# A change to a kernel

A Trainium2 kernel in raw Bass. Each change is traced through the code before it is run; then its result is given, and at the end why.

## The inputs

From the reference program:

~~~python
kernel_name = 'mk_gnn_resnorm_d4_gnn_r32_ee6f84'
~~~

The reference program's inputs, by name, type and shape:

~~~text
x: float32 [2048, 64]
src: int32 [65536]
dst: int32 [65536]
edge_attr_16: float32 [65536, 16]
L0_gnn_Wq: float32 [64, 64]
L0_gnn_bq: float32 [64]
L0_gnn_Wk: float32 [64, 64]
L0_gnn_bk: float32 [64]
L0_gnn_Wv: float32 [64, 64]
L0_gnn_bv: float32 [64]
L0_gnn_Wo: float32 [64, 64]
L0_gnn_bo: float32 [64]
L0_gnn_pos_enc: float32 [125, 4, 16]
L1_gnn_W_l: float32 [64, 64]
L1_gnn_b_l: float32 [64]
L1_gnn_W_r: float32 [64, 64]
L1_gnn_b_r: float32 [64]
L1_gnn_W_e: float32 [64, 16]
L1_gnn_att: float32 [1, 8, 8]
L1_gnn_bias: float32 [64]
L1_gnn_gamma: float32 [64]
L1_gnn_beta: float32 [64]
L2_gnn_W1: float32 [128, 128]
L2_gnn_b1: float32 [128]
L2_gnn_W2: float32 [128, 64]
L2_gnn_b2: float32 [64]
L3_gnn_w_neigh: float32 [64, 64]
L3_gnn_w_self: float32 [64, 64]
L3_gnn_b_self: float32 [64]
~~~

## The kernel

This version passes the check below. Parts that the changes do not touch are left out, as marked.

~~~python
import math
import concourse.bass as bass
from concourse import mybir
from contextlib import ExitStack
F32 = mybir.dt.float32
BF16 = mybir.dt.bfloat16
F16 = mybir.dt.float16
I32 = mybir.dt.int32
ALU = mybir.AluOpType
ACT = mybir.ActivationFunctionType
AX = mybir.AxisListType
N = 2048
E = 65536
C = 64
P = 128
NB = N // P
# ... lines 17 to 26 left out
KVOL = 125
NI = -(-N // KVOL)
H0, D0 = 4, 16
H1, D1 = 8, 8
ED = 16
HID = 128
NG = P // H1
KG = NPAIR // NG
TL = KG * P
EXT = KG // 2
# ... lines 37 to 43 stand in the diff
GS = 4
FAR = G - 1
IDW = 2 * P + EC
TWICE = GS - 1
SUMW = C + H1 + 1
W8 = 8
QA = E // P + N // W8
# ... lines 51 to 57 left out
NAB = 8
AB = N // NAB
PAIRS = NB // 2
TAIL = N - NB * KVOL
LEFT = P - KVOL
QN = 512
LAST_PLACE = (NAB - 1) * NB * AB + (RING // PW - 1) * PW * W8
def build(nc, io, out):
    ctx = ExitStack()
    with ctx:
# ... lines 68 to 70 left out
        def S(name):
            if name not in sems:
                sems[name] = ctx.enter_context(nc.semaphore(name))
            return sems[name]
        xl_dram = nc.dram_tensor("xl_table", (N, C), F32, kind="Internal").ap()
        a_dram = nc.dram_tensor("a_table", (N, HID), F32, kind="Internal").ap()
        x3_dram = nc.dram_tensor("x3_table", (N, C), F32, kind="Internal").ap()
# ... lines 78 to 80 left out
        ident = sb("ident", [P, P])
        ones = sb("ones", [P, P])
        ones_b = sb("ones_b", [P, P], BF16)
        zeros = sb("zeros", [1, 512], BF16)
# ... lines 85 to 89 left out
        headmask = sb("headmask", [P, P])
        hm = sb("hm", [P, C])
        wq = sb("wq", [C + 1, 2 * C])
        wo = sb("wo", [C, C])
        wlr = sb("wlr", [C + 1, 2 * C])
# ... lines 95 to 106 left out
        nrm = sb("nrm", [P, H0])
        xT = sb("xT", [C + 1, N])
        cnt = sb("cnt", [P, NB])
        rdeg = sb("rdeg", [P, NB])
        kvn = sb("kvn", [NI, 2 * C])
# ... lines 112 to 121 left out
        adj = sb("adj", [P, NB * N + (RING // PW - 1) * PW * W8])
        def carve(home, at, shape, dt=F32, parts=P):
            n = math.prod(shape)
            words = n if dt in (F32, I32) else n // 2
            assert at[0] + words <= home.shape[1], (at, words)
            v = home[0:parts, at[0]:at[0] + words]
            at[0] += words
            if dt != F32:
                v = v.bitcast(dt)
            names = [chr(97 + i) for i in range(len(shape))]
            if len(shape) > 1:
                v = v.rearrange(f"p ({' '.join(names)}) -> p {' '.join(names)}",
                                **{k: d for k, d in zip(names[1:], shape[1:])})
            return v
        at = [0]
# ... lines 137 to 141 left out
        nqT = carve(low, at, [N])
        at = [0]
# ... lines 144 to 148 left out
        at = [0]
# ... lines 150 to 153 left out
        adjB = adj[:, 0:NB * N].rearrange("p (k i n) -> p k i n", k=NAB, i=NB)
        at = [0]
        tab3 = carve(low, at, [3, NB * HID], BF16)
# ... lines 157 to 164 left out
        at = [0]
# ... lines 166 to 183 left out
        tab = brk[:, 0:NB * HID]
        sq = lg[:, 0:NB * HID]
        rows = keyT[:, 0:NB * HID]
        sumT = run[0:SUMW, 0:N]
        crow = xT[0:1, 0:12 * P].rearrange("p (k c) -> p k c", k=12)
        at = [0]
        aggT2 = carve(low, at, [N])
        rows2 = carve(low, at, [NB * HID])
        at = [4608]
        sq2 = carve(low, at, [NB * C])
        x3t = carve(low, at, [NB, C])
        at = [0]
# ... lines 196 to 220 left out
        more_p = carve(adj, at, [NPT])
        wkv = carve(adj, at, [2 * C])
        wraw = carve(adj, at, [4 * C])
        weraw = carve(adj, at, [G * ED])
# ... lines 225 to 231 stand in the diff
        flat = ps[:, :, :].rearrange("p a b -> p (a b)")
        acc = ps[:, 0:4, :].rearrange("p a b -> p (a b)")
        top = ps[:, 4:8, :].rearrange("p a b -> p (a b)")
        kv = [ps[:, 4 + s, :] for s in range(SLOTS)]
        ga = [ps[:, 6 + s, :] for s in range(SLOTS)]
        halves = ((0, P), (P, NT - P))
        def split(ap, width):
            return ap.rearrange("p (b c) -> p b c", c=width)
        def done(eng, name, m):
            if isinstance(m, int) and m < 0:
                return
            eng.wait_ge(S(name), m + 1)
# ... lines 244 to 255 left out
            def wait_next(name):
                seen[name] = seen.get(name, 0) + 1
                eng.wait_ge(S(name), seen[name])
# ... lines 259 to 264 left out
        @block.sync
        def _(sp):
            wait_next = counted(sp)
            def load(dst, src, name):
# ... lines 269 to 281 stand in the diff
                (wlr[C:C + 1, C:2 * C], io["L1_gnn_b_r"][None, :]),
                (wns[C:C + 1, C:2 * C], io["L3_gnn_b_self"][None, :]),
                (w1a[:, :], io["L2_gnn_W1"][0:C, :]), (w1b[0:C, :], io["L2_gnn_W1"][C:2 * C, :]),
                (w1b[C:C + 1, :], io["L2_gnn_b1"][None, :]), (w2[:, :], io["L2_gnn_W2"])]
# ... lines 286 to 292 stand in the diff
            load(ids_dram[0:P, :], idrow[0], "ids_out")
            load(ids_dram[P:NT, :], idrow[1][0:NT - P, :], "ids_out")
            for k in reversed(range(NAB)):
                if k:
                    done(sp, "adj_diff", NAB - 1 - k)
                else:
                    sp.wait_ge(S("adj_out"), NOA + 1)
                for r in range(LEFT):
# ... lines 301 to 307 stand in the diff
                load(idx[u][:, :], srcI[:, bass.ds(batch * GS * G, GS * G)], f"{layer}_idx{u}")
            def batches(body, after):
                def turn(t, following):
                    for u in range(NIX):
# ... lines 312 to 315 left out
                with sp.Fori(1, NQ // (NIX * GS) - 1) as t:
                    turn(t, after[0])
                turn(NQ // (NIX * GS) - 1, after[1])
            def landed(layer, s, i):
                sp.wait_ge(S(f"{layer}_rows{s}"), i * (16 * far(layer, s)) + 16 * far(layer, s))
                sp.nop(nofuse=True)
            attrs_dram = io["edge_attr_16"].rearrange("(u t p) k -> p u t k", p=P, t=DUO)
            def bring_attrs(q, s):
# ... lines 324 to 326 left out
                done(sp, "l1_tr", q - GS)
                sp.nop(nofuse=True)
                for u in range(UP):
                    load(split(atr[s % GS][:, u * DUO * ED:(u + 1) * DUO * ED], ED),
                         attrs_dram[:, bass.ds(duos[u], 1), :, :].rearrange("p o t k -> p (o t) k"),
                         f"l1_attr{s % GS}")
            def keep(q, s, i):
                landed("l1", s, i)
                done(sp, "l1_near", q)
                sp.nop(nofuse=True)
                load(spill_dram[:, bass.ds(q, 1), :].rearrange("p o c -> p (o c)"), g64[s], f"l1_spill{s}")
# ... lines 338 to 340 left out
            sp.wait_ge(S("adj_spill"), 16 * NAB)
# ... lines 342 to 344 left out
            for s in range(GS):
                sp.wait_ge(S(f"l1_spill{s}"), 16 * NQ // GS)
            for s in range(1, GS):
                sp.wait_ge(S(f"l1_attr{s}"), 16 * UP * NQ // GS + 16 * UP)
# ... lines 349 to 356 left out
            sp.wait_ge(S("a_out"), 16)
            sp.wait_ge(S("tables_made"), 2)
# ... lines 359 to 363 left out
            sp.wait_ge(S("agg_made"), 1)
# ... lines 365 to 369 left out
            sp.wait_ge(S("x3_out"), 16)
# ... lines 371 to 374 left out
            for name, n in (("result_out", 1), ("ids_out", 2), ("xl_out", 1), ("a_out", 1), ("x3_out", 1),
                            ("adj_spill", NAB)):
                sp.wait_ge(S(name), 16 * n)
        @block.gpsimd
        def _(pool):
# ... lines 380 to 382 left out
            pool.memset(ident[:, :], 0.0).then_inc(S("pool_set"), 1)
            pool.memset(gmask[:, :], 1.0).then_inc(S("pool_set"), 1)
            pool.wait_ge(S("pool_set"), 2)
            pool.affine_select(out=ident[:, :], in_=ident[:, :], compare_op=ALU.not_equal, fill=1.0, base=0,
                               pattern=[[-1, P]], channel_multiplier=1).then_inc(S("ident"), 1)
# ... lines 388 to 392 left out
            pool.memset(headmask[:, :], 1.0).then_inc(S("pool_set"), 1)
# ... lines 394 to 398 left out
            pool.affine_select(out=split(headmask[:, :], D0), in_=split(headmask[:, :], D0), compare_op=ALU.is_ge, fill=0.0,
                               base=D0 - 1, pattern=[[D0, P // D0], [0, D0]], channel_multiplier=-1) \
                .then_inc(S("headmask"), 1)
            pool.memset(kk, 0.0).then_inc(S("kk_zero"), 1)
            def gather(layer, table, dst, used):
                def turn(t):
                    for u in range(NIX):
                        pool.wait_ge(S(f"{layer}_idx{u}"), 16 * t + 16)
                        for r in range(GS):
# ... lines 408 to 412 left out
                            for j in range(far(layer, r)):
                                pool.indirect_dma_start(dst(r, j), None, table[:, :],
# ... lines 415 to 430 left out
        def _(pe):
            wait_next = counted(pe)
            def transpose_nodes(src, width, made):
                for b in range(NB):
# ... lines 435 to 446 stand in the diff
                wait_next("sums_free")
                for k in range(4):
                    pe.matmul(ps[:, k, :], zeros[0:1, 0:P], zeros[0:1, :], start=True, stop=True,
                              skip_group_check=True)
# ... lines 451 to 455 left out
            def target(q, s, j, part, width, places, table, start, stop):
                return pe.matmul(ga[s % SLOTS][:, j * width:(j + 1) * width], ohT[s % SLOTS][:, j * P:(j + 1) * P],
                                 table[:, part, :][:, bass.ds(places[j // DUO], width)], start=start, stop=stop,
                                 skip_group_check=True)
            def take_near(layer, q, s, table, between=None):
# ... lines 461 to 464 left out
                for b in range(NB):
                    if layer == "l1" and b % (NB // CUTS) == 0:
                        done(pe, f"{layer}_ohS", CUTS * q + b // (NB // CUTS))
                    for part in range(3):
                        last = pe.matmul(kv[s % SLOTS][:, C:2 * C], ohS[s % SLOTS][:, b, :],
                                         table(part, b), start=b == 0 and part == 0,
                                         stop=b == NB - 1 and part == 2, skip_group_check=True)
# ... lines 472 to 475 left out
            def take_nearer(q, s, i, table):
                pe.wait_ge(S("l1_ohX"), i * CUTS + CUTS)
                pe.nop(nofuse=True)
                for b in range(NB):
                    for part in range(3):
                        last = pe.matmul(kv[s % SLOTS][:, 0:C], ohX[:, b, :], table(part, b),
                                         start=b == 0 and part == 0, stop=b == NB - 1 and part == 2,
                                         skip_group_check=True)
                last.then_inc(S("l1_near_ps"), 1)
            wait_next("begunA_made")
            for a, n in ((0, 512), (512, QA - 512)):
                for j in range(GA):
                    last = pe.matmul(flat[:, a:a + n], ones_b[:, :], begunA[:, j, a:a + n], start=j == 0,
                                     stop=j == GA - 1)
            last.then_inc(S("countA_ps"), 1)
            wait_next("begunB_made")
            for h in range(GA // DUO):
# ... lines 493 to 499 stand in the diff
                    pe.matmul(flat[:, 1024 + a:1024 + a + n], lo_b[:, e], selA[:, j, a:a + n], start=j == 0,
                              stop=j == GA - 1, skip_group_check=True)
                    pe.matmul(flat[:, 2048 + a:2048 + a + n], cc_b[:, e], selA[:, j, a:a + n], start=j == 0,
                              stop=False, skip_group_check=True)
                    pe.matmul(flat[:, 2048 + a:2048 + a + n], w_b[:, e], selA[:, j, a:a + n], start=False,
                              stop=False, skip_group_check=True)
                last = pe.matmul(flat[:, 2048 + a:2048 + a + n], ones_b[0:1, :], negw[0:1, a:a + n], start=False,
# ... lines 507 to 512 stand in the diff
                        j = h * DUO + k
# ... lines 514 to 520 stand in the diff
                    pe.transpose(ps[0:n, 6 + k, j * P:(j + 1) * P], split(dstC, G)[:, a:a + n, j], ident[:, :])
                pe.transpose(ps[0:n, k, 0:P], split(srcF, G)[:, a:a + n, FAR], ident[:, :])
# ... lines 523 to 549 stand in the diff
                pe.matmul(ps[:, 4 + k, :], ones[0:NI, :], spread_f[0:NI, k * 512:(k + 1) * 512], start=True, stop=True)
            pe.matmul(ps[:, 6, 0:C], ones[0:NI, :], spread_f[0:NI, NB * C:NI * C], start=True, stop=True)
            for p in range(PAIRS + 1):
# ... lines 553 to 558 stand in the diff
                    max_val=(RING - 1) * P,
                    skip_runtime_bounds_check_because="masked to the ring where the table is made")
                for u in range(AOPS):
                    done(pe, "adj_oh", i * AOPS + u)
                    done(pe, "adj_out", i * AOPS + u - 2)
                    for r in range(STA):
                        e, j = divmod(r, GA)
                        last = pe.matmul(flat[:, bass.ds(slots[u * STA + r], P)], ohA[u][:, 2 * e, :, j],
                                         ohA[u][:, 2 * e + 1, :, j], start=False, stop=True, skip_group_check=True)
                    last.then_inc(S("adj_sum"), 1)
            groups(pe, count_edges)
            def weigh(m, n, p, quarter):
                done(pe, "l0_prod", m - 4)
                o = ps[:, 4 + m % 4, :]
                if p == PAIRS:
                    pe.wait_ge(S(f"tail_in{quarter}"), 32 * LEFT)
                    pe.matmul(o[0:C, :], kkt, tail[:, quarter * QN:(quarter + 1) * QN], start=True, stop=True,
                              skip_group_check=True).then_inc(S("l0_g"), 1)
                    return
                for e in range(2):
                    last = pe.matmul(o, kk[:, 2 * p + e, :], adjB[:, 2 * quarter:2 * quarter + 2, 2 * p + e, :],
                                     start=e == 0, stop=e == 1, skip_group_check=True)
                last.then_inc(S("l0_g"), 1)
            def gather_values(m, n, p):
                parts = P if p < PAIRS else C
# ... lines 584 to 586 left out
                last = pe.matmul(ps[0:C, 2 + n % 2, :], vv[0:parts, p, :], prodT[m % SLOTS][0:parts, :], start=p == 0,
                                 stop=p == PAIRS, skip_group_check=True)
                last.then_inc(S("l0_v"), 1)
            def project0(n, quarter):
                done(pe, "aggT0_made", n)
                for b in range(4 * quarter, 4 * quarter + 4):
                    last = pe.matmul(acc[:, b * C:(b + 1) * C], aggT0[0:C, b * P:(b + 1) * P], wo[:, :], start=True,
                                     stop=True, skip_group_check=True)
                if n == 3:
# ... lines 596 to 604 stand in the diff
                    if n and p == 2:
                        project0(n - 1, quarter + 1)
            gather_values(m, 3, PAIRS)
# ... lines 608 to 614 stand in the diff
                pe.transpose(ps[0:G * ED, s % SLOTS, 0:P], atr[s][:, :], ident[:, :]).then_inc(S("l1_tr"), 1)
            def take1(q, s, i, places):
                xl = lambda part, b: tab3[:, part, b * P:b * P + C]
                done(pe, "l1_z", q - SLOTS)
                done(pe, "l1_atT", q)
                pe.matmul(ga[s % SLOTS][:, 0:G * C], atT[s % SLOTS][:, :], web[:, :, :].rearrange("p j c -> p (j c)"),
                          start=True, stop=False, skip_group_check=True)
                done(pe, "l1_ohT", q)
                def targets(b):
                    if b % 4 < 3:
                        last = target(q, s, b // 4, b % 4, C, places, tab3[:, :, C:NB * P], False, b == NB - 2)
# ... lines 626 to 630 left out
            known = {}
            def step1(q, s, i):
                if s % 2 == 0:
                    two = bring_places(q + 1, 2)
# ... lines 635 to 640 stand in the diff
            take1(0, 0, 0, bring_places(0, 1))
            steps(pe, step1)
            done(pe, "l1_near", NQ - 1)
            bank = 0
            for by_tile, made in ((brk, "l1_keys"), (run, "l1_logits")):
                wait_next(made)
                for k in range(0, KG, 4):
                    done(pe, "bank_out", bank - 8)
                    for j in range(min(4, KG - k)):
                        last = pe.transpose(ps[:, bank % 8, j * P:(j + 1) * P], by_tile[:, (k + j) * P:(k + j + 1) * P],
                                            ident[:, :])
# ... lines 652 to 655 left out
            for k in range(4):
                last = pe.matmul(ps[0:1, k, 0:P], ends[:, k:k + 1], ident[:, :], start=True, stop=True)
# ... lines 658 to 662 left out
            for n, k in enumerate(range(0, KG, 4)):
                done(pe, "ex_made", min(k + 3, KG - 1) // EXT)
                done(pe, "ex_out", n - 8)
                for j in range(min(4, KG - k)):
                    last = pe.transpose(ps[:, n % 8, j * P:(j + 1) * P], lgT[:, (k + j) * P:(k + j + 1) * P],
                                        ident[:, :])
# ... lines 669 to 697 left out
            def turn_near2(q, s):
                done(pe, "l2_near", q)
                pe.nop(nofuse=True)
                pe.transpose(kv[s % SLOTS][0:C, P:2 * P], near[s][:, :], ident[:, :]).then_inc(S("l2_near_tr"), 1)
            def project_near2(q, s):
                done(pe, "l2_nearT", q)
                pe.matmul(ga[s % SLOTS][:, FAR * HID:G * HID], atT[s % SLOTS][:, :], w1a[:, :], start=False, stop=True,
                          skip_group_check=True).then_inc(S("l2_ga"), 1)
# ... lines 706 to 745 left out
            for n, quarter in enumerate((1, 2, 3, 0)):
                if quarter:
                    pe.wait_ge(S("adj_in"), 16 * (NAB - 2))
# ... lines 749 to 751 left out
                for i in range(NB):
                    last = pe.matmul(ps[0:C, 4 + quarter, :], x3t[:, i, :], adjB[:, 2 * quarter:2 * quarter + 2, i, :],
                                     start=i == 0, stop=i == NB - 1, skip_group_check=True)
                last.then_inc(S("l3_sum"), 1)
            project(lambda b: acc[:, b * C:(b + 1) * C], xT, wns[:, C:2 * C], C)
            for n, quarter in enumerate((1, 2, 3, 0)):
                done(pe, "l3_aggT", n)
                for b in range(4 * quarter, 4 * quarter + 4):
                    last = pe.matmul(acc[:, NB * C + b * C:NB * C + (b + 1) * C], aggT2[0:C, b * P:(b + 1) * P],
                                     wns[0:C, 0:C], start=True, stop=True, skip_group_check=True)
            last.then_inc(S("proj_ps"), 1)
        @block.scalar
        def _(act):
            wait_next = counted(act)
            def copy_banks(dst, width, ready, made):
                for k in range(4):
                    wait_next(ready)
                    act.activation(dst[0:width, k * 512:(k + 1) * 512], ps[0:width, 4 + k, :], ACT.Copy) \
                        .then_inc(S(made), 1)
            def bring_ids(layer, q, s):
# ... lines 772 to 774 left out
                act.dma_start(idb[s % GS][:, 0:wide], ids_dram[bass.ds(q, 1), 0:wide].to_broadcast([P, wide])) \
                    .then_inc(S(f"{layer}_ids{s % GS}"), 16)
            def keep_near(layer, q, s, used, dst, cols):
                done(act, f"{layer}_near_ps", q)
                done(act, used, q - GS)
                act.activation(dst, kv[s % SLOTS][:, cols], ACT.Copy).then_inc(S(f"{layer}_near"), 1)
            AHEAD = GS - 1
# ... lines 782 to 794 stand in the diff
                rows_of = adj[:, bass.ds(dst, NB * AB)].rearrange("p (i n) -> p i n", n=AB)
                act.activation(rows_of[:, :, 0:PW * W8].rearrange("p i (w n) -> p w i n", n=W8),
                               flat[:, bass.ds(src, PW * P)].rearrange("p (w i n) -> p w i n", w=PW, n=W8), ACT.Copy) \
                    .then_inc(S("adj_out"), 1)
# ... lines 799 to 811 left out
            take_pair((RING // PW - 1) * PW * P, LAST_PLACE)
            for n, quarter in enumerate((3, 2, 1, 0)):
                done(act, "l0_v", (n + 1) * (PAIRS + 1) - 1)
                act.activation(aggT0[0:C, quarter * QN:(quarter + 1) * QN], ps[0:C, 2 + n % 2, :], ACT.Copy) \
# ... lines 816 to 821 stand in the diff
                bring_ids("l1", q, q)
            def attrs(q, s):
                done(act, "l1_tr", q)
                done(act, "l1_ga", q - SLOTS)
                act.activation(atT[s % SLOTS][:, :], ps[0:G * ED, s % SLOTS, 0:P], ACT.Copy).then_inc(S("l1_atT"), 1)
            def near1(q, s, i):
# ... lines 828 to 830 left out
                keep_near("l1", q, s, "l1_z", g64[s % GS][:, n * C:G * C], slice((n - FAR + 1) * C, 2 * C))
            def marks_T(q, s, i):
                act.wait_ge(S(f"l1_ids{s}"), i * 16 + 16)
                done(act, "l1_ohT", q - 1)
                act.activation(apart, idb[s][:, P:P + EC], ACT.Square, bias=minus_p[:, 0:1]) \
# ... lines 836 to 854 left out
            for dst in (keyT, lgT):
# ... lines 856 to 878 left out
            for k in range(4):
                act.activation(sumT[:, k * 512:(k + 1) * 512], ps[0:SUMW, k, :], ACT.Copy).then_inc(S("sumT_made"), 1)
# ... lines 881 to 911 left out
        def _(v):
            wait_next = counted(v)
            chain = [0]
            def link(ins):
                chain[0] += 1
                ins.then_inc(S("vector_chain"), 1)
                v.wait_ge(S("vector_chain"), chain[0])
# ... lines 919 to 966 left out
            link(v.tensor_single_scalar(f3, f3, WHOLE_NUMBERS, op=ALU.subtract))
            link(v.scalar_tensor_tensor(out=tmp_f, in0=f3, scalar=-float(NB), in1=k_f, op0=ALU.mult, op1=ALU.add))
            link(v.tensor_tensor(tmp_f, tmp_f, i_f, ALU.subtract))
# ... lines 970 to 972 left out
            link(v.scalar_tensor_tensor(out=f3, in0=f3, scalar=float(KVOL), in1=k_f, op0=ALU.add, op1=ALU.subtract))
# ... lines 974 to 976 left out
            link(v.tensor_scalar(tileA, flat[:, 0:QA], -1.0, None, ALU.add))
            for j in range(GA):
                v.tensor_scalar(selA[:, j, :], tileA, tiA[:, j:j + 1], None, ALU.is_equal)
            link(v.tensor_tensor(wrow[0:1, :], colA[0:1, :], tileA[0:1, :], ALU.subtract))
            link(v.tensor_single_scalar(negw[0:1, :], wrow[0:1, :], -256.0, op=ALU.mult))
            v.sem_inc(S("selA_made"), 1)
            wait_next("begunB_ps")
            link(v.tensor_scalar(cqb, flat[:, 3072:3072 + NUT], -1.0, None, ALU.add))
            for j in range(GA // DUO):
                v.tensor_scalar(selB[:, j, :], cqb, tiB[:, j:j + 1], None, ALU.is_equal)
            link(v.tensor_tensor(bqb, colA[:, 0:NUT], cqb, ALU.subtract))
            v.sem_inc(S("selB_made"), 1)
# ... lines 989 to 996 left out
            link(v.tensor_scalar(pair_i[0:1, :, :], pair_i[0:1, :, :], float(N // W8 // PW - 1), None, ALU.add))
            link(v.tensor_single_scalar(ring_i[0:1, :, :], pair_i[0:1, :, :], RING // PW - 1, op=ALU.bitwise_and))
            v.tensor_single_scalar(turns_of[:, :, 0, :], ring_i[0:1, :, :], float(PW * P), op=ALU.mult)
            link(v.tensor_single_scalar(pair_i[0:1, :, :], pair_i[0:1, :, :], N // W8 // PW - RING // PW,
                                        op=ALU.bitwise_and))
# ... lines 1002 to 1007 stand in the diff
                            ALU.max, ALU.min)
            wait_next("dstB_ps")
            def in_turn(at_):
                return flat[:, at_:at_ + 1024].rearrange("p (k u) -> p u k", k=DUO)[:, 0:NUT, :]
            link(v.tensor_copy(split(dstK[:, :], DUO), in_turn(3072)))
            link(v.tensor_tensor(split(dstL[:, :], DUO), split(dstK[:, :], DUO),
                                 bqb[:, :, None].to_broadcast([P, NUT, DUO]), ALU.subtract))
            link(v.tensor_scalar(dstC, dstL[:, :], -1.0, float(P), ALU.max, ALU.min))
            wait_next("srcB_ps")
            link(v.tensor_copy(split(srcF, DUO), in_turn(0)))
# ... lines 1018 to 1028 left out
            v.sem_inc(S("idrow_made"), 1)
            wait_next("wt_ps")
            v.tensor_copy(wlr[0:C, :], ps[0:C, 0, 0:2 * C])
            v.tensor_copy(wns[0:C, :], ps[0:C, 0, 2 * C:4 * C])
            v.wait_ge(S("gmask"), 1)
# ... lines 1034 to 1063 stand in the diff
            wait_next("kkv_ps")
            for e in range(2):
                v.tensor_tensor(kk[0:KVOL, e::2, e * C:(e + 1) * C],
                                split(top[0:KVOL, 0:NB * C], C)[:, e::2, :],
                                pos[0:KVOL, None, :].to_broadcast([KVOL, PAIRS, C]), ALU.add)
# ... lines 1069 to 1076 stand in the diff
                    ids = idsA[:, bass.ds((i * AOPS + u) * 2, 2), :, :].rearrange("p g f j -> p (g f) j")
                    v.tensor_tensor(ohA[u], ids[:, :, None, :].to_broadcast([P, 4, P, GA]),
                                    kcolA[:, None, :, :].to_broadcast([P, 4, P, GA]), ALU.is_equal) \
                        .then_inc(S("adj_oh"), 1)
            groups(v, edge_marks)
            def keep_counts(k, i, n):
                last = v.tensor_tensor(adjB[:, k, i:i + n, :], adjB[:, k, i:i + n, :], adjB[:, k - 1, i:i + n, :],
                                       ALU.subtract)
# ... lines 1085 to 1092 stand in the diff
                    parts = P if p < PAIRS else C
                    done(v, "l0_g", m)
# ... lines 1095 to 1100 stand in the diff
                            keep_counts(k, p % (PAIRS // 2) * 4, 4)
            def thirds(dst3, src, tmp):
                link(v.tensor_copy(dst3(0), src))
                link(v.tensor_tensor(tmp, src, dst3(0), ALU.subtract))
                link(v.tensor_copy(dst3(1), tmp))
                link(v.tensor_tensor(tmp, tmp, dst3(1), ALU.subtract))
                link(v.tensor_copy(dst3(2), tmp))
# ... lines 1108 to 1114 left out
            def onehot_S(layer, q, s, i, k):
# ... lines 1116 to 1119 left out
                part = slice(k * NB // CUTS, (k + 1) * NB // CUTS)
                v.tensor_tensor(ohS[s % SLOTS][:, part, :], ids[:, None, :].to_broadcast([P, NB // CUTS, P]),
                                node16[:, part, :], ALU.is_equal).then_inc(S(f"{layer}_ohS"), 1)
            def onehot_X(q, s, i, k):
# ... lines 1124 to 1127 left out
                part = slice(k * NB // CUTS, (k + 1) * NB // CUTS)
                v.tensor_tensor(ohX[:, part, :], ids[:, None, :].to_broadcast([P, NB // CUTS, P]),
                                node16[:, part, :], ALU.is_equal).then_inc(S("l1_ohX"), 1)
            def onehot(layer, q, bufs, s, a=0, n=G):
                if a == 0:
                    done(v, f"{layer}_sum", q - len(bufs))
                last = v.tensor_tensor(bufs[s % len(bufs)][:, a:a + n, :], col_f[:, None, 0:P].to_broadcast([P, n, P]),
                                       dstL[:, bass.ds(q * G + a, n)][:, :, None].to_broadcast([P, n, P]), ALU.is_equal)
                if a + n == G:
                    last.then_inc(S(f"{layer}_oh"), 1)
            def norm(dst, sq, gamma=None):
                link(v.reduce_sum(st1[:, :], h[:, :, :], AX.X))
                link(v.tensor_single_scalar(st1[:, :], st1[:, :], 1.0 / C, op=ALU.mult))
                link(v.tensor_tensor(h[:, :, :], h[:, :, :], per_row(st1), ALU.subtract))
                link(v.tensor_tensor(split(sq[:, 0:NB * C], C), h[:, :, :], h[:, :, :], ALU.mult))
                link(v.reduce_sum(st2[:, :], split(sq[:, 0:NB * C], C), AX.X))
                v.tensor_scalar(st2[:, :], st2[:, :], 1.0 / C, 1e-5, ALU.mult, ALU.add).then_inc(S("square_sum"), 1)
                wait_next("root")
                link(v.reciprocal(st3[:, :], st2[:, :]))
                if gamma is None:
                    v.tensor_tensor(dst, h[:, :, :], per_row(st3), ALU.mult).then_inc(S("x_made"), 1)
                    return
                link(v.tensor_tensor(h[:, :, :], h[:, :, :], per_row(st3), ALU.mult))
# ... lines 1151 to 1157 stand in the diff
                                        op0=ALU.mult, op1=ALU.add))
            norm(x[:, :, :], sq0)
            v.wait_ge(S("adj_spill"), 16 * NAB)
            for s in range(SLOTS):
# ... lines 1162 to 1170 stand in the diff
                v.reduce_sum(lg[:, bass.ds(q * G * H1, G * H1)], split(wgt[:, :], D1), AX.X).then_inc(S("l1_lg"), 1)
            def step1(q, s, i):
                late = {0: (0, 1), 1: (2, 3)}.get(s, ())
                def marks(k):
# ... lines 1175 to 1191 left out
                v.tensor_tensor(split(wgt[:, :], C), split(lky[:, :], C),
                                vecs[:, VATT:VATT + 1, :].to_broadcast([P, G, C]), ALU.mult) \
# ... lines 1194 to 1203 left out
            def by_group(t):
                return t.rearrange("p (g k) -> p g k", g=NG)[:, :, :, None].to_broadcast([P, NG, KG, H1])
# ... lines 1206 to 1258 left out
            for k in range(0, KG, EXT):
                part = slice(k * P, (k + EXT) * P)
                v.tensor_tensor(lgT[:, part], lgT[:, part], run[:, part], ALU.subtract).then_inc(S("shift_made"), 1)
            for s in range(SLOTS, GS):
                v.memset(pay1b[s][:, :, C + H1:SUMW], 1.0)
            v.sem_inc(S("sums_free"), 1)
# ... lines 1265 to 1291 left out
            wait_next("proj_ps")
            v.tensor_copy(rows[:, 0:NB * HID], acc).then_inc(S("a_made"), 1)
            wait_next("proj_ps")
            link(v.tensor_copy(tab, top))
            thirds(lambda k: tab3[:, k, :], tab, sq)
            v.sem_inc(S("sums_free"), 1)
# ... lines 1298 to 1300 left out
            v.sem_inc(S("tables_made"), 1)
# ... lines 1302 to 1321 left out
            v.tensor_copy(rows2, acc).then_inc(S("agg_made"), 1)
            link(v.tensor_tensor(h[:, :, :], over(vecs, VB2), per_row(cnt), ALU.mult))
            wait_next("proj_ps")
# ... lines 1325 to 1328 left out
            wait_next("proj_ps")
# ... lines 1330 to 1338 left out
def kernel(**inputs):
# ... lines 1340 to 1344 left out
    arrays, io = {}, {}
    for name in _INS:
        a = _np.ascontiguousarray(inputs[name])
        arrays[f"in_{name}_dram"] = a
        io[name] = nc.dram_tensor(f"in_{name}_dram", a.shape, _mybir.dt.from_np(a.dtype), kind="ExternalInput").ap()
# ... lines 1350 to 1353 left out
~~~

## The check

Each version is built for the chip and then run in the instruction-level simulator with its race detector on. The run must end, and the outputs must be finite and agree with the reference within bounds. A version can fail by a data race, a semaphore race, a deadlock, NaN or inf, wrong values, a read of memory that it has not written, or a refusal by the build. The simulator fills memory that was never written with NaN and refuses most reads of bytes that still belong to an earlier tile.

## Change 1, to the kernel above

~~~diff
--- before.py
+++ after.py
@@ -37,7 +37,8 @@
 NKB = -(-KG // 4)
 NIX = 2
 CUTS = 4
-NW = 28
+NW = 19
+NQW = 9
 WHOLE_NUMBERS = 1.5 * 2 ** 23
 BIG = 1e30
 SLOTS = 2
@@ -225,7 +226,8 @@
         pos = carve(adj, at, [C])
         sqs = carve(adj, at, [2 * C])
         sqT = carve(adj, at, [N])
-        nrmT = carve(adj, at, [N])
+        qn = carve(adj, at, [N])
+        nrmq = carve(adj, at, [NB * H0])
         pick = carve(adj, at, [NI + 1, C])
         spread_k = carve(adj, at, [NI, C])
         ps = ctx.enter_context(nc.psum_tensor("ps", [P, 8, 512], F32))
@@ -269,13 +271,15 @@
                 sp.dma_start(dst, src).then_inc(S(name), 16)
             load(dst_i, io["dst"].rearrange("(c e) -> c e", e=EC), "dst_in")
             load(src_i, io["src"].rearrange("(c e) -> c e", e=EC), "src_in")
-            load(x[:, :, :], io["x"].rearrange("(b p) c -> p b c", p=P), "w_in")
-            weights = [
+            load(x[:, :, :], io["x"].rearrange("(b p) c -> p b c", p=P), "x_in")
+            first_weights = [
                 (wq[0:C, 0:C], io["L0_gnn_Wq"]), (wq[0:C, C:2 * C], io["L0_gnn_Wq"]),
                 (wq[C:C + 1, 0:C], io["L0_gnn_bq"][None, :]), (wq[C:C + 1, C:2 * C], io["L0_gnn_bq"][None, :]),
                 (wkv[0:C, 0:C], io["L0_gnn_Wk"]), (wkv[0:C, C:2 * C], io["L0_gnn_Wv"]),
                 (wkv[C:C + 1, 0:C], io["L0_gnn_bk"][None, :]), (wkv[C:C + 1, C:2 * C], io["L0_gnn_bv"][None, :]),
-                (wo[:, :], io["L0_gnn_Wo"]), (pos[0:KVOL, :], io["L0_gnn_pos_enc"].rearrange("k h d -> k (h d)")),
+                (pos[0:KVOL, :], io["L0_gnn_pos_enc"].rearrange("k h d -> k (h d)"))]
+            weights = [
+                (wo[:, :], io["L0_gnn_Wo"]),
                 (wraw[0:C, 0:C], io["L1_gnn_W_l"]), (wraw[0:C, C:2 * C], io["L1_gnn_W_r"]),
                 (wraw[0:C, 2 * C:3 * C], io["L3_gnn_w_neigh"]), (wraw[0:C, 3 * C:4 * C], io["L3_gnn_w_self"]),
                 (split(weraw[0:C, :], ED), io["L1_gnn_W_e"][:, None, :].to_broadcast([C, G, ED])), (wlr[C:C + 1, 0:C], io["L1_gnn_b_l"][None, :]),
@@ -286,7 +290,9 @@
             spread = [io["L0_gnn_bo"], io["L1_gnn_att"].rearrange("a h c -> (a h c)"), io["L1_gnn_bias"],
                       io["L1_gnn_gamma"], io["L1_gnn_beta"], io["L2_gnn_b2"]]
             weights += [(vecs[:, i, :], v[None, :].to_broadcast([P, C])) for i, v in enumerate(spread)]
-            assert len(weights) == NW
+            assert len(first_weights) == NQW and len(weights) == NW
+            for dst, src in first_weights:
+                load(dst, src, "q_in")
             for dst, src in weights:
                 load(dst, src, "w_in")
             wait_next("idrow_made")
@@ -301,7 +307,7 @@
                     load(tail[r * NB:(r + 1) * NB, k * AB:(k + 1) * AB], adjB[KVOL + r:KVOL + r + 1, k, :, :],
                          f"tail_in{k // 2}")
                 load(adj_dram[k], adj[:, k * NB * AB:(k + 1) * NB * AB], "adj_spill")
-            wait_next("xl_made")
+            sp.wait_ge(S("xl_made"), 4)
             load(xl_dram.rearrange("(b p) c -> p b c", p=P), split(rows[:, 0:NB * C], C), "xl_out")
             wait_next("steps_made")
             def indices(layer, u, batch):
@@ -435,12 +441,14 @@
                     last = pe.transpose(top[0:width, b * P:(b + 1) * P], src(b), ident[:, :])
                     if b % 4 == 3:
                         last.then_inc(S(made), 1)
-            def project(dst, lhs, weight, width, name=None, ready=None, start=True, stop=True):
+            def project(dst, lhs, weight, width, name=None, ready=None, start=True, stop=True, bank_done=None):
                 for b in range(NB):
                     if ready and b % 4 == 0:
                         wait_next(ready)
                     last = pe.matmul(dst(b), lhs[:, b * P:(b + 1) * P], weight, start=start, stop=stop,
                                      skip_group_check=True)
+                    if bank_done and b % 4 == 3:
+                        last.then_inc(S(bank_done), 1)
                 if name:
                     last.then_inc(S(name), 1)
             def zero_sums():
@@ -493,7 +501,23 @@
                 last = pe.matmul(flat[:, 3072:3072 + NUT], ones_b[:, :], begunB[:, h, :], start=h == 0,
                                  stop=h == GA // DUO - 1)
             last.then_inc(S("begunB_ps"), 1)
+            wait_next("ident")
+            pe.wait_ge(S("x_in"), 16)
+            for b in range(NB):
+                last = pe.transpose(flat[0:C, 1024 + b * P:1024 + (b + 1) * P], x[:, b, :], ident[:, :])
+                if b % 4 == 3:
+                    last.then_inc(S("xT_ps"), 1)
+            pe.wait_ge(S("q_in"), 16 * NQW)
+            for b in range(NB):
+                if b % 4 == 0:
+                    wait_next("xT_made")
+                last = pe.matmul(flat[:, 1024 + b * P:1024 + (b + 1) * P], xT[:, b * P:(b + 1) * P], wq[:, :], start=True,
+                                 stop=True, skip_group_check=True)
+                if b % 4 == 3:
+                    last.then_inc(S("q_ps"), 1)
+            pe.matmul(ps[0:NI, 7, 0:2 * C], xT[:, 0:NI], wkv[0:C + 1, :], start=True, stop=True).then_inc(S("kv_ps"), 1)
             wait_next("selA_made")
+            pe.wait_ge(S("q_taken"), 4)
             for a, n in ((0, 512), (512, QA - 512)):
                 for j in range(GA):
                     e = slice(j * P, (j + 1) * P)
@@ -507,6 +531,7 @@
                                  stop=True, skip_group_check=True)
             last.then_inc(S("idsA_ps"), 1)
             wait_next("selB_made")
+            wait_next("kvn_taken")
             for made, at_, table in (("dstB_ps", 3072, dst_f), ("srcB_ps", 0, src_f)):
                 for k in range(DUO):
                     for h in range(GA // DUO):
@@ -514,7 +539,6 @@
                         last = pe.matmul(flat[:, at_ + k * 512:at_ + k * 512 + NUT], table[:, j * P:(j + 1) * P],
                                          selB[:, h, :], start=h == 0, stop=h == GA // DUO - 1)
                 last.then_inc(S(made), 1)
-            wait_next("ident")
             wait_next("steps_made")
             for k, (a, n) in enumerate(halves):
                 for j in range(G):
@@ -523,27 +547,12 @@
                 last = pe.transpose(ps[0:n, k, P:2 * P], split(srcF, G)[:, a:a + n, FAR - 1], ident[:, :])
             last.then_inc(S("idrow_ps"), 1)
             wait_next("idrow_made")
-            pe.wait_ge(S("w_in"), 16 * (NW + 1))
+            pe.wait_ge(S("w_in"), 16 * NW)
             for k in range(4):
                 pe.transpose(ps[0:C, 0, k * C:(k + 1) * C], wraw[0:C, k * C:(k + 1) * C], ident[0:C, 0:C])
             pe.matmul(ps[0:G * ED, 1, 0:C], weraw[0:C, :], ident[0:C, 0:C],
                       start=True, stop=True).then_inc(S("wt_ps"), 1)
-            transpose_nodes(lambda b: x[:, b, :], C, "xT_ps")
-            wait_next("wt_made")
-            for k in range(4):
-                wait_next("xT_made")
-                pe.matmul(ps[:, k, :], wq[:, :], xT[:, k * 512:(k + 1) * 512], start=True, stop=True) \
-                    .then_inc(S("qT_ps"), 1)
-            pe.matmul(ps[0:NI, 4, 0:2 * C], xT[:, 0:NI], wkv[0:C + 1, :], start=True, stop=True) \
-                .then_inc(S("kv_ps"), 1)
-            wait_next("kvn_taken")
-            pe.wait_ge(S("headmask"), 1)
-            for k in range(4):
-                wait_next("sqT_made")
-                last = pe.matmul(ps[:, 4 + k, :], headmask[:, :], sqT[:, k * 512:(k + 1) * 512], start=True, stop=True)
-            last.then_inc(S("ss_ps"), 1)
             wait_next("kvn_made")
-            pe.wait_ge(S("square_sum"), 3)
             spread_f = spread_k.rearrange("p i c -> p (i c)")
             pick_f = pick.rearrange("p i c -> p (i c)")
             for k in range(2):
@@ -553,6 +562,18 @@
                 o = ps[:, 7, p * C:(p + 1) * C] if p < PAIRS else ps[:, 6, C:2 * C]
                 last = pe.matmul(o, pick_f[0:NI, p * 2 * C:(p + 1) * 2 * C], kvn[:, C:2 * C], start=True, stop=True)
             last.then_inc(S("kkv_ps"), 1)
+            wait_next("wt_made")
+            wait_next("nq_made")
+            for b in range(NB):
+                last = pe.transpose(acc[:, b * P:(b + 1) * P], qn[:, b * P:(b + 1) * P], ident[:, :])
+                if b % 4 == 3:
+                    last.then_inc(S("nqT_ps"), 1)
+            pe.wait_ge(S("nqT_made"), 4)
+            wait_next("kk_made")
+            for k in range(8):
+                last = pe.matmul(ps[:, k, :], zeros[0:1, 0:P], zeros[0:1, :], start=True, stop=True,
+                                 skip_group_check=True)
+            last.then_inc(S("ps_zero"), 1)
             def count_edges(i):
                 _, slots = nc.values_load_multi_w_load_instructions(
                     slotE[0:1, bass.ds(i * TURN_A, TURN_A)], engines=(mybir.EngineType.PE,), min_val=0,
@@ -596,9 +617,14 @@
                     last.then_inc(S("proj_ps"), 1)
             pe.wait_ge(S("adj_out"), NOA + 1)
             for n, quarter in enumerate((3, 2, 1, 0)):
-                done(pe, "adj_diff", NAB - 1 - max(2 * quarter, 1))
+                if n:
+                    done(pe, "adj_diff", NAB - 1 - max(2 * quarter, 1))
                 for p in range(PAIRS + 1):
                     m = n * (PAIRS + 1) + p
+                    if n == 0 and p < PAIRS and p % 2 == 0:
+                        done(pe, "first_diff", p // 2)
+                    if n == 0 and p == PAIRS:
+                        done(pe, "adj_diff", 1)
                     weigh(m, n, p, quarter)
                     if m:
                         gather_values(m - 1, (m - 1) // (PAIRS + 1), (m - 1) % (PAIRS + 1))
@@ -608,7 +634,7 @@
             project0(3, 0)
             wait_next("x_made")
             transpose_nodes(lambda b: x[:, b, :], C, "xT_ps")
-            project(lambda b: acc[:, b * P:(b + 1) * P], xT, wlr[:, :], P, "proj_ps", "xT_made")
+            project(lambda b: acc[:, b * P:(b + 1) * P], xT, wlr[:, :], P, ready="xT_made", bank_done="xl_ps")
             def turn_attrs(q, s, i):
                 pe.wait_ge(S(f"l1_attr{s}"), i * (16 * UP) + 16 * UP)
                 pe.nop(nofuse=True)
@@ -635,6 +661,7 @@
                     known[0], known[1] = two[0:UP], two[UP:2 * UP]
                 turn_attrs(q + 2, (s + 2) % GS, i + (s + 2) // GS)
                 take1(q + 1, (s + 1) % GS, i, known[s % 2])
+            done(pe, "low_made", 3)
             wait_next("tables_made")
             for q in range(2):
                 turn_attrs(q, q, 0)
@@ -782,13 +809,20 @@
             def root(dst, src):
                 wait_next("square_sum")
                 act.activation(dst, src, ACT.Sqrt).then_inc(S("root"), 1)
-            copy_banks(xT, C, "xT_ps", "xT_made")
             for k in range(4):
-                wait_next("qT_ps")
-                act.activation(sqT[:, k * 512:(k + 1) * 512], ps[:, k, :], ACT.Square).then_inc(S("sqT_made"), 1)
+                wait_next("xT_ps")
+                act.activation(xT[0:C, k * 512:(k + 1) * 512], ps[0:C, 2 + k, :], ACT.Copy).then_inc(S("xT_made"), 1)
+            for k in range(4):
+                wait_next("q_ps")
+                act.activation(qn[:, k * 512:(k + 1) * 512], ps[:, 2 + k, :], ACT.Copy)
+                act.activation(split(sqT[:, k * 4 * C:(k + 1) * 4 * C], C), split(ps[:, 2 + k, :], P)[:, :, 0:C], ACT.Square) \
+                    .then_inc(S("q_taken"), 1)
             root(nrm[0:NI, 0:H0], nrm[0:NI, 0:H0])
             root(nrm[0:KVOL, 0:H0], nrm[0:KVOL, 0:H0])
-            root(nrmT, nrmT)
+            root(nrmq, nrmq)
+            for k in range(4):
+                wait_next("nqT_ps")
+                act.activation(nqT[:, k * 512:(k + 1) * 512], ps[:, k, :], ACT.Copy).then_inc(S("nqT_made"), 1)
             act.wait_ge(S("ids_out"), 32)
             act.wait_ge(S("ps_zero"), 1)
             def take_pair(src, dst):
@@ -816,6 +850,18 @@
                     .then_inc(S("aggT0_made"), 1)
             root(st2[:, :], st2[:, :])
             copy_banks(xT, C, "xT_ps", "xT_made")
+            def low_part(k):
+                done(act, "rest_made", k)
+                act.activation(tab3[:, 2, k * 512:(k + 1) * 512], tab[:, k * 512:(k + 1) * 512], ACT.Copy) \
+                    .then_inc(S("low_made"), 1)
+            for k in range(4):
+                wait_next("xl_ps")
+                act.activation(tab3[:, 0, k * 512:(k + 1) * 512], ps[:, k, :], ACT.Copy).then_inc(S("hi_made"), 1)
+                act.activation(split(rows[:, k * 4 * C:(k + 1) * 4 * C], C), split(ps[:, k, :], P)[:, :, 0:C], ACT.Copy) \
+                    .then_inc(S("xl_made"), 1)
+                if k:
+                    low_part(k - 1)
+            low_part(3)
             wait_next("steps_made")
             act.wait_ge(S("adj_spill"), 16 * NAB)
             for q in range(GS):
@@ -1002,6 +1048,35 @@
             link(v.tensor_single_scalar(pair_i[0:1, :, :], pair_i[0:1, :, :], float(NB * AB * PW // RING), op=ALU.mult))
             link(v.tensor_single_scalar(ring_i[0:1, :, :], ring_i[0:1, :, :], float(PW * W8), op=ALU.mult))
             link(v.tensor_tensor(turns_of[:, :, 1, :], ring_i[0:1, :, :], pair_i[0:1, :, :], ALU.add))
+            def normalise(dst, src, parts, heads):
+                w = heads * D0
+                link(v.tensor_tensor(sqs[0:parts, 0:w], src, src, ALU.mult))
+                link(v.reduce_sum(nrm[0:parts, 0:heads], split(sqs[0:parts, 0:w], D0), AX.X))
+                v.tensor_single_scalar(nrm[0:parts, 0:heads], nrm[0:parts, 0:heads], 1e-24, op=ALU.max) \
+                    .then_inc(S("square_sum"), 1)
+                wait_next("root")
+                link(v.reciprocal(nrm[0:parts, 0:heads], nrm[0:parts, 0:heads]))
+                link(v.tensor_tensor(split(dst, D0), split(src, D0),
+                                     nrm[0:parts, 0:heads, None].to_broadcast([parts, heads, D0]), ALU.mult))
+            wait_next("kv_ps")
+            v.tensor_copy(kvn[:, :], ps[0:NI, 7, 0:2 * C]).then_inc(S("kvn_taken"), 1)
+            wait_next("kvn_taken")
+            v.wait_ge(S("ident"), 1)
+            v.tensor_copy(pick[0:NI, :, :], ident[0:NI, 0:NI + 1, None].to_broadcast([NI, NI + 1, C]))
+            normalise(kvn[:, 0:C], kvn[:, 0:C], NI, H0)
+            v.tensor_tensor(spread_k[0:NI, :, :], pick[0:NI, 0:NI, :], kvn[:, None, 0:C].to_broadcast([NI, NI, C]),
+                            ALU.mult).then_inc(S("kvn_made"), 1)
+            normalise(pos[0:KVOL, :], pos[0:KVOL, :], KVOL, H0)
+            v.wait_ge(S("q_taken"), 4)
+            link(v.reduce_sum(nrmq, split(sqT[:, 0:NB * C], D0), AX.X))
+            v.tensor_single_scalar(nrmq, nrmq, 1e-24, op=ALU.max).then_inc(S("square_sum"), 1)
+            wait_next("root")
+            link(v.reciprocal(nrmq, nrmq))
+            for e in range(2):
+                half = qn.rearrange("p (b e h d) -> p b e h d", e=2, h=H0, d=D0)[:, :, e, :, :]
+                last = v.tensor_tensor(half, half, nrmq.rearrange("p (b h) -> p b h", h=H0)[:, :, :, None]
+                                       .to_broadcast([P, NB, H0, D0]), ALU.mult)
+            last.then_inc(S("nq_made"), 1)
             wait_next("idsA_ps")
             v.tensor_copy(idsA[:, :, 0, :], flat[:, 1024:1024 + QA].rearrange("p (g j) -> p g j", j=GA))
             v.tensor_scalar(idsA[:, :, 1, :], flat[:, 2048:2048 + QA].rearrange("p (g j) -> p g j", j=GA), -1.0, 128.0,
@@ -1034,30 +1109,6 @@
             for j in range(G):
                 last = v.tensor_scalar(web[:, j, :], ps[0:G * ED, 1, 0:C], gmask[:, j:j + 1], None, ALU.mult)
             last.then_inc(S("wt_made"), 1)
-            def normalise(dst, src, parts, heads):
-                w = heads * D0
-                link(v.tensor_tensor(sqs[0:parts, 0:w], src, src, ALU.mult))
-                link(v.reduce_sum(nrm[0:parts, 0:heads], split(sqs[0:parts, 0:w], D0), AX.X))
-                v.tensor_single_scalar(nrm[0:parts, 0:heads], nrm[0:parts, 0:heads], 1e-24, op=ALU.max) \
-                    .then_inc(S("square_sum"), 1)
-                wait_next("root")
-                link(v.reciprocal(nrm[0:parts, 0:heads], nrm[0:parts, 0:heads]))
-                link(v.tensor_tensor(split(dst, D0), split(src, D0),
-                                     nrm[0:parts, 0:heads, None].to_broadcast([parts, heads, D0]), ALU.mult))
-            wait_next("kv_ps")
-            v.tensor_copy(kvn[:, :], ps[0:NI, 4, 0:2 * C]).then_inc(S("kvn_taken"), 1)
-            wait_next("kvn_taken")
-            v.wait_ge(S("ident"), 1)
-            v.tensor_copy(pick[0:NI, :, :], ident[0:NI, 0:NI + 1, None].to_broadcast([NI, NI + 1, C]))
-            normalise(kvn[:, 0:C], kvn[:, 0:C], NI, H0)
-            v.tensor_tensor(spread_k[0:NI, :, :], pick[0:NI, 0:NI, :], kvn[:, None, 0:C].to_broadcast([NI, NI, C]),
-                            ALU.mult).then_inc(S("kvn_made"), 1)
-            normalise(pos[0:KVOL, :], pos[0:KVOL, :], KVOL, H0)
-            wait_next("ss_ps")
-            v.tensor_single_scalar(nrmT, top, 1e-24, op=ALU.max).then_inc(S("square_sum"), 1)
-            wait_next("root")
-            link(v.reciprocal(nrmT, nrmT))
-            v.tensor_tensor(nqT, nrmT, acc, ALU.mult)
             v.wait_ge(S("headmask"), 1)
             link(v.tensor_tensor(hm[:, :], headmask[:, 0:C], headmask[:, C:2 * C], ALU.add))
             v.wait_ge(S("kk_zero"), 1)
@@ -1069,8 +1120,7 @@
             v.tensor_tensor(kkt, ps[0:TAIL, 6, 0:C], pos[0:TAIL, :], ALU.add)
             v.tensor_tensor(vv[:, 0:PAIRS, :], split(ps[:, 7, :], C), hm[:, None, :].to_broadcast([P, PAIRS, C]), ALU.mult)
             link(v.tensor_tensor(vv[:, PAIRS, :], ps[:, 6, C:2 * C], hm[:, :], ALU.mult))
-            link(v.memset(flat, 0.0))
-            v.sem_inc(S("ps_zero"), 1)
+            v.sem_inc(S("kk_made"), 1)
             def edge_marks(i):
                 for u in range(AOPS):
                     done(v, "adj_sum", i * AOPS + u - AOPS)
@@ -1085,8 +1135,12 @@
                 if i + n == NB:
                     last.then_inc(S("adj_diff"), 1)
             v.wait_ge(S("adj_out"), NOA + 1)
-            keep_counts(NAB - 1, 0, NB)
-            keep_counts(NAB - 2, 0, NB)
+            def first_counts(c):
+                keep_counts(NAB - 1, c * 4, 4)
+                keep_counts(NAB - 2, c * 4, 4)
+                v.sem_inc(S("first_diff"), 1)
+            first_counts(0)
+            first_counts(1)
             for n, quarter in enumerate((3, 2, 1, 0)):
                 for p in range(PAIRS + 1):
                     m = n * (PAIRS + 1) + p
@@ -1095,6 +1149,8 @@
                     done(v, "l0_v", m - SLOTS)
                     v.tensor_tensor(prodT[m % SLOTS][0:parts, :], ps[0:parts, 4 + m % 4, :],
                                     nqT[0:parts, quarter * QN:(quarter + 1) * QN], ALU.mult).then_inc(S("l0_prod"), 1)
+                    if n == 0 and p in (0, 2):
+                        first_counts(2 + p // 2)
                     if p < PAIRS:
                         k = 2 * quarter - 1 - p // (PAIRS // 2)
                         if k > 0:
@@ -1151,7 +1207,6 @@
                 link(v.tensor_tensor(h[:, :, :], h[:, :, :], over(vecs, VGAMMA), ALU.mult))
                 link(v.tensor_tensor(h[:, :, :], h[:, :, :], over(vecs, VBETA), ALU.add))
                 link(v.tensor_single_scalar(h[:, :, :], h[:, :, :], 0.0, op=ALU.max))
-            accb = split(acc, P)
             wait_next("proj_ps")
             link(v.tensor_tensor(h[:, :, :], split(acc[:, 0:NB * C], C), over(vecs, VBO), ALU.add))
             link(v.scalar_tensor_tensor(out=h[:, :, :], in0=x[:, :, :], scalar=2.0, in1=h[:, :, :],
@@ -1162,9 +1217,12 @@
                 v.memset(pay[s][:, :, C + H1:SUMW], 1.0)
             link(v.scalar_tensor_tensor(out=node16, in0=col_f[:, 0:NB, None].to_broadcast([P, NB, P]),
                                         scalar=float(P), in1=part_f[:, :, None].to_broadcast([P, NB, P]), op0=ALU.mult, op1=ALU.add))
-            wait_next("proj_ps")
-            v.tensor_copy(split(rows[:, 0:NB * C], C), accb[:, :, 0:C]).then_inc(S("xl_made"), 1)
-            thirds(lambda k: tab3[:, k, :], acc, tab)
+            for k in range(4):
+                part = slice(k * 512, (k + 1) * 512)
+                wait_next("hi_made")
+                link(v.tensor_tensor(tab[:, part], acc[:, part], tab3[:, 0, part], ALU.subtract))
+                link(v.tensor_copy(tab3[:, 1, part], tab[:, part]))
+                v.tensor_tensor(tab[:, part], tab[:, part], tab3[:, 1, part], ALU.subtract).then_inc(S("rest_made"), 1)
             v.sem_inc(S("tables_made"), 1)
             def logits(q):
                 done(v, "l1_wgt", q)
~~~

### Trace

1. Hunks in order.
- Constants: `NW = 19`, `NQW = 9`.
- Carves in `adj`: `nrmT` gives way to `qn` [N] and `nrmq` [64].
- Sync: x on `x_in`; nine loads on `q_in`; the rest on `w_in`; `xl_made` awaited at 4.
- PE: `project` gets `bank_done`. x transposes and q go to flat 1024..3071 (banks 2-5), kv to bank 7, with waits on `q_taken` and `kvn_taken`. The old qT and headmask matmuls go. Transposes of `qn` go to banks 0-3, and zero matmuls to all 8 banks give `ps_zero`. Also `first_diff` waits, `xl_ps`, and a `low_made` wait.
- ACT: xT, `qn`, `sqT`, roots, `nqT`; later `hi_made`, `xl_made`, `low_made`.
- DVE: `normalise` moved earlier, `nrmq`, `nq_made`, `kk_made`, `first_counts`, and the split of xl per bank.

2. DMA counts. `first_weights` has 2+2+2+2+1 = 9. `weights` has wo 1, wraw 4, weraw 1, three biases, four layer-2 entries and 6 spread rows: 19. PE waits `16 * NQW` and `16 * NW`. DVE reads `pos` only after `kv_ps`, which PE gives after its `q_in` wait. These agree. Any further `w_in` wait would stand in lines left out.

3. First PSUM stage. begunA lies in banks 0-1, begunB in bank 6. Transposes b=0..3 fill bank 2; ACT copies it and raises `xT_made` to 1; PE's q for b=0..3 waits for 1 and overwrites bank 2. The last group uses bank 5 at 4. kv in bank 7 is clear of DVE's reads of flat 0:768 and 3072. The selA matmuls need banks 2-5 and wait `q_taken` 4, raised by the second ACT read of each bank. dstB reaches bank 7 after `kvn_taken`. Closed.

4. Who writes row C of xT (the ones) before q? The writer is in lines left out, so nothing can be concluded. wq's row C comes by `q_in`.

5. Algebra. q is [node, 2C] per block. `sqT` holds 16 blocks of 64; `reduce_sum` over 16 gives 64 = NB*H0 values, the width of `nrmq`. The view `(b e h d)` is 16*2*4*16 = 2048, and both halves are scaled. A transpose of each 128-column block gives channel by node, the layout of the old `nqT`. Values are right.

6. Could the roots deadlock? ACT does xT, q, then three roots. DVE gives `square_sum` for kvn, pos and nrmq in that order. PE reaches `kv_ps` without needing selA. The printed order has no cycle. `xT_ps` goes to 4 here and 5..8 later, which fits `copy_banks`.

7. Among the removed waits: `square_sum` 3, headmask, `ss_ps`. The spread and pick matmuls to banks 4-7 follow `idrow_made`, after DVE has taken idsA and dst. Banks 0-1 for the `qn` transposes follow `wt_made`. DVE reads banks 4-7 for kk and vv meanwhile, so the banks are disjoint. Zeroing waits `nqT_made` 4 and `kk_made`; `kk_made` follows a `link` on the last read. Zero matmuls with start=True leave all bits set over zeros, so counts with start=False add onto 0. Good. The memset of `zeros` is not printed.

8. The order of differences. For n=0, quarter 3: `first_counts(0)`, `(1)`, then `(2)` after m=0 and `(3)` after m=2. Block k=5 is reduced at p=0 for rows 0..3, where block 6 was done by chunk 0; at p=1 rows 4..7; at p=2 rows 8..11 (chunk 2); at p=3 rows 12..15 (chunk 3). Each difference reads its neighbour before that one changes. `adj_diff` reaches 1 and 2 in chunk 3, and p=8 waits for 2. PE at p=4 needs chunk 2, released by m=0. No deadlock and no wrong order in the arithmetic.

9. What does `first_diff` prove? `first_counts` is `keep_counts(NAB - 1, c * 4, 4)`, `keep_counts(NAB - 2, c * 4, 4)`, `v.sem_inc(S("first_diff"), 1)`. For c=0, i+n = 4, so neither subtraction carries an increment, and there is no `link`. The Trainium skill's PSUM page says semaphore operations are sequencer instructions that wait only for earlier ones to be dispatched, so such an increment is no completion signal. PE then does `done(pe, "first_diff", 0)` and reads `adjB[:, 6:8, 0, :]`. Its other waits are `adj_out`, earlier than the subtraction, and `l0_prod` at m-4 < 0, which returns at once. So PE's read of block 6, rows 0 and 1, is not ordered after DVE's write. By contrast `kk_made`, `selA_made` and `selB_made` each follow a `link`. This is a data race on `adj`. Chunk 1, at p=2, is equally unguarded.

10. The xl split. ACT copies bank k to `tab3[:, 0]` with `hi_made`, then at once reads `ps[:, k, :]` again into `rows`. DVE waits `hi_made` and reads `acc[:, part]`, the same bank k, all partitions. Does any line part ACT's second read from DVE's? `xl_made` is awaited only by sync in the printed lines. So for k=0 both engines read bank 0 unordered. The skill's PSUM page counts ScalarE read with VectorE read on one bank and quadrant as a collision. This is a second conflict, later in time.

11. `tables_made` also follows an unlinked op, but PE waits `low_made` 4, and ACT's low parts wait `rest_made`. The `tab3[:, 1]` copies are linked. That one closes. sync waits `xl_made` 4, matching four increments.

12. Space: `adj` grows by 64 words, a small amount; the total cannot be formed from the printed lines.

13. Weighing: early stages, counts and arithmetic hold. The first fault met is the bare `first_diff` increment behind subtractions in flight, read by PE. After it comes the shared bank in the xl split. Both are accesses that nothing orders, so a report of a data race is forecast. The remaining doubt is how the builder realises `sem_inc` and whether two reads are flagged.

Verdict before the run: it fails with a data race (chance of passing: 27 in 100).

### Result

The version failed with a data race.

~~~text
RaceCondition: Single-core race (core 0)
READ(adj) without proper synchronization with prior op WRITE(adj) which is DVE instruction #216, but this READ is only synchronized with DVE instructions through #215.
Prior Instruction I-6324 : DVE TensorTensor wait:S[adj_out]>=97 out=[dt.float32@adj_set+28672:[[32960, 128], [1, 1024]]] in=[dt.float32@adj_set+28672:[[32960, 128], [1, 1024]], dt.float32@adj_set+24576:[[32960, 128], [1, 1024]]] op=AluOpType.subtract 
Current Instruction I-2162 :  PE Matmult wait:S[first_diff]>=1 out=[dt.float32@ps_set+2048:[[4096, 128], [1, 512]]] in=[dt.float32@adj_set+24576:[[32960, 128], [4096, 2], [1, 256]], dt.float32@low_set+5120:[[9792, 128], [1, 128]]] start_tensor_calc=True stop_tensor_calc=False tile_size=(128, 128) tile_position=(0, 0) 
  Fi
~~~

## Trying a fix

Step 9 found it: PE's I-2162 waits `first_diff` 1, yet DVE's I-6324 (#216, block 7 minus block 6) is synchronised only through #215. A subtraction must carry the increment; chunk 3's already carries `adj_diff`, so PE waits there. Step 10's shared bank is mended through `xl_made`.

~~~diff
--- before.py
+++ after.py
@@ -622,7 +622,7 @@
                 for p in range(PAIRS + 1):
                     m = n * (PAIRS + 1) + p
-                    if n == 0 and p < PAIRS and p % 2 == 0:
+                    if n == 0 and p < PAIRS - 2 and p % 2 == 0:
                         done(pe, "first_diff", p // 2)
-                    if n == 0 and p == PAIRS:
+                    if n == 0 and p == PAIRS - 2:
                         done(pe, "adj_diff", 1)
                     weigh(m, n, p, quarter)
@@ -857,5 +857,5 @@
             for k in range(4):
                 wait_next("xl_ps")
-                act.activation(tab3[:, 0, k * 512:(k + 1) * 512], ps[:, k, :], ACT.Copy).then_inc(S("hi_made"), 1)
+                act.activation(tab3[:, 0, k * 512:(k + 1) * 512], ps[:, k, :], ACT.Copy)
                 act.activation(split(rows[:, k * 4 * C:(k + 1) * 4 * C], C), split(ps[:, k, :], P)[:, :, 0:C], ACT.Copy) \
                     .then_inc(S("xl_made"), 1)
@@ -1135,9 +1135,11 @@
                 if i + n == NB:
                     last.then_inc(S("adj_diff"), 1)
+                return last
             v.wait_ge(S("adj_out"), NOA + 1)
             def first_counts(c):
                 keep_counts(NAB - 1, c * 4, 4)
-                keep_counts(NAB - 2, c * 4, 4)
-                v.sem_inc(S("first_diff"), 1)
+                last = keep_counts(NAB - 2, c * 4, 4)
+                if (c + 1) * 4 < NB:
+                    last.then_inc(S("first_diff"), 1)
             first_counts(0)
             first_counts(1)
@@ -1220,5 +1222,5 @@
             for k in range(4):
                 part = slice(k * 512, (k + 1) * 512)
-                wait_next("hi_made")
+                wait_next("xl_made")
                 link(v.tensor_tensor(tab[:, part], acc[:, part], tab3[:, 0, part], ALU.subtract))
                 link(v.tensor_copy(tab3[:, 1, part], tab[:, part]))
~~~

The block 6 subtraction now signals at its completion, after the block 7 one in DVE's queue, and PE waits for chunks 0 to 2 by `first_diff` and for chunk 3 by `adj_diff` 2 at p=6. Chunk 3 is issued after m=2, so no cycle arises. `xl_made` follows both ACT reads of a bank. No space changes. The main risk is a hidden fault in the xl split or the left-out carves; passing is likelier than not. Chance of passing: 77 in 100.

The patched version passed the check.

The pass confirms the `first_diff` handover in the simulator; nothing was run on a chip. The patch cures the fault. "A subtraction must carry the increment" is too strong: for chunks 0 to 2, whose subtractions carry no other increment, a `link` on the block 6 subtraction before the bare `sem_inc` would also serve. PE keeps its staged start. The `xl_made` hunk was not tested alone, so it is not proven; it gives up the overlap of ACT's copy into `rows` with DVE's subtraction on the same bank.

## Why change 1 failed

The rule comes from the Trainium skill's PSUM page: a semaphore operation on the sequencer waits only for earlier instructions to be dispatched, whereas an increment attached to an engine instruction fires on completion. Before the change each whole-block subtraction carried `adj_diff`, and PE waited for two of them before its first read of quarter 3. By that page a chip can be harmed too: PE may read counts not yet differenced.

The trace in hindsight. The forecast was right. Step 9 decided it. It named block 6; the message names block 7, and PE's operand spans both.

Step 9's "Chunk 1, at p=2, is equally unguarded" goes too far. `gather_values(0)` precedes `weigh` at m = 2 and reads the product DVE issued after `first_counts(1)`. Its wait is in left-out lines, so chunk 1 is likely ordered by it.

Step 10's two reads of one bank stood in the failing version. In the patched version DVE waits for `xl_made`, which follows both of ACT's reads, so the pair is ordered. Whether the checker flags that pair: not run.

Steps 4 and 7 left the ones row and `zeros` open; the pass of the patched version settles them for the simulator. Step 12's "`adj` grows by 64 words" is wrong as worded: the tensor keeps its size, and only the space carved out of it grows by the 64 words of `nrmq`.

To carry over. When a change splits a block of work and signals each piece with a bare `sem_inc`, check that the piece's last engine instruction carries the increment, that a wait or an explicit drain for it comes first, or that the reader also waits for a later compute increment of that engine. When it lets two engines read one PSUM bank in turn, check that the handover increment sits on the first engine's last read of that bank, on a later compute instruction of that engine, or behind a wait or an explicit drain for that read.
